# A change to a kernel

A Trainium2 kernel in raw Bass. Each change is traced through the code before it is run; then its result is given, and at the end why.

## The inputs

The reference program's inputs, by name, type and shape:

~~~text
L0_attn_x: float32 [2, 1024, 128]
L0_attn_Wq: float32 [128, 128]
L0_attn_Wk: float32 [128, 128]
L0_attn_Wv: float32 [128, 128]
L0_attn_Wo: float32 [128, 128]
L0_attn_Wd: float32 [1, 128]
L0_attn_bd: float32 [1]
L0_attn_out_scale: float32 [1]
L0_ffn_routers: float32 [4, 128, 16]
L0_ffn_W1: float32 [16, 128, 512]
L0_ffn_W2: float32 [16, 512, 128]
L1_attn_W_ctrl: float32 [128, 864]
L1_attn_b_ctrl: float32 [864]
L1_attn_W_block: float32 [64, 2, 2]
L1_attn_qconv_w: float32 [128, 4]
L1_attn_kconv_w: float32 [128, 4]
L1_attn_vconv_w: float32 [128, 4]
L1_attn_rms_m_w: float32 [8]
L1_attn_rms_v_w: float32 [128]
L1_attn_W_out: float32 [256, 128]
L1_attn_b_out: float32 [128]
L1_ffn_router_w: float32 [8, 128]
L1_ffn_router_b: float32 [8]
L1_ffn_expert_w: float32 [8, 128, 128]
L1_ffn_expert_b: float32 [8, 128]
~~~

## The kernel

This version passes the check below. Parts that the changes do not touch are left out, as marked.

~~~python
import math
import concourse.bass as bass
from concourse import mybir
from contextlib import ExitStack
F32 = mybir.dt.float32
BF16 = mybir.dt.bfloat16
I32 = mybir.dt.int32
ALU = mybir.AluOpType
ACT = mybir.ActivationFunctionType
AX_X = mybir.AxisListType.X
def build(nc, ins, out):
    x_in = ins["L0_attn_x"]
    B, S, D = x_in.shape
    P = 128
    N = B * S
    NT = N // P
    TB = S // P
    routers, W1, W2 = ins["L0_ffn_routers"], ins["L0_ffn_W1"], ins["L0_ffn_W2"]
    L, _, E = routers.shape
    FF = W1.shape[2]
    FC = FF // P
    NS = NT + E - 1
    SCALE = float(D) ** -0.5
    G = 4
    NG = NT // G
# ... lines 26 to 28 left out
    E1 = ins["L1_ffn_expert_w"].shape[0]
    HD = ins["L1_attn_rms_m_w"].shape[0]
    H = D // HD
# ... lines 32 to 34 left out
    OFF = [sum(sizes[:n]) for n in range(len(sizes) + 1)]
    C = N // P
    NC = S // C
# ... lines 38 to 43 stand in the diff
    y_dram = nc.dram_tensor("results", [N + NS * P, D], F32, kind="Internal")
    with ExitStack() as ctx:
        def sb(name, shape, dt=F32):
            return ctx.enter_context(nc.sbuf_tensor(name, shape, dt))
        def sem(name):
            return ctx.enter_context(nc.semaphore(name))
        PS = ctx.enter_context(nc.psum_tensor("PS", [P, 8, 512], F32))
        W1s = sb("W1s", [P, E * FF])
        W2s = sb("W2s", [P, E * FC * D])
        xres = sb("xres", [P, NT, D])
        xrow = sb("xrow", [P, NT, XW])
        xcur = xrow[:, :, 0:D]
        xT = sb("xT", [P, N])
        slotbuf = sb("slotbuf", [P, 4 * S])
# ... lines 58 to 60 left out
        vtok = sb("vtok", [P, NT, D])
# ... lines 62 to 64 left out
        ident = sb("ident", [P, P])
# ... lines 66 to 69 left out
        after = sb("after", [P, P])
# ... lines 71 to 79 left out
        wT = sb("wT", [P, 4, D])
# ... lines 81 to 85 left out
        ex = sb("ex", [P, NT, E])
        rt = sb("rt", [P, NT, E])
        hot = sb("hot", [P, NT, E], BF16)
        hotf = sb("hotf", [P, NT, E])
        mx = sb("mx", [P, NT])
        esum = sb("esum", [P, NT])
        wprob = sb("wprob", [P, NT])
        first = sb("first", [P, NT])
# ... lines 94 to 106 left out
        hTs = hbuf[:, 0:2 * FF].rearrange("p (b f) -> p b f", b=2)
        xring = hbuf[:, 2 * FF:2 * FF + R * XW].rearrange("p (r d) -> p r d", r=R)
# ... lines 109 to 114 stand in the diff
        ebias = ew_raw[:, 0:G, :]
        rw1 = sb("rw1", [P, E1])
# ... lines 117 to 122 left out
        ogbias = sb("ogbias", [P, D])
        obias = sb("obias", [P, D])
# ... lines 125 to 128 left out
        wmcol = sb("wmcol", [P, 1])
        wvcol = sb("wvcol", [P, 2])
# ... lines 131 to 149 stand in the diff
        pre = W1s[:, 0:3 * B * (K - 1 + S)].rearrange("p (n b t) -> p n b t", n=3, b=B)
        post = [u[4], u[5], u[6]]
        sqb = u[7]
        u0p, u1p = swt[:, 0, :], swt[:, 1, :]
        angp, kp, cosp = retT[:, :], dist[:, :], W1s[:, 7 * S:8 * S]
        sinp = kp
        mpl = slotbuf[:, :].rearrange("p (r i t) -> p r i t", r=2, i=2)
        zneg = hbuf[:, :].rearrange("p (r t) -> p r t", r=2)
# ... lines 158 to 161 left out
        xcur_f = xrow[:, :, :].rearrange("p t d -> p (t d)")[:, 0:N]
# ... lines 163 to 166 left out
        qeffT = u[4].rearrange("p (t c) -> p t c", t=C)
        olocT = swt[:, :, :].rearrange("p b (t c) -> p (b t) c", c=P)
        PT = qT[:, 0:S].rearrange("p (i c) -> p i c", i=HD)
        QT0 = kT[:, S:U]
        QT = qT[:, S:U].rearrange("p (j c) -> p j c", j=HD)
# ... lines 172 to 186 stand in the diff
        ld_w1 = sem("ld_w1")
# ... lines 188 to 192 left out
        pool_seq = sem("pool_seq")
        dve_seq = sem("dve_seq")
# ... lines 195 to 233 left out
        st_out = sem("st_out")
        ld_l1 = sem("ld_l1")
        ld_ebias = sem("ld_ebias")
        consts1 = sem("consts1")
# ... lines 238 to 243 left out
        pd_mm = sem("pd_mm")
        pd_ev = sem("pd_ev")
# ... lines 246 to 259 left out
        rT_ev = sem("rT_ev")
        trans_mm = sem("trans_mm")
        trans_ev = sem("trans_ev")
        bd_ready = sem("bd_ready")
        s0_ready = sem("s0_ready")
        scan_mm = [sem(f"scan_mm{b}") for b in range(B)]
        s_ready = [sem(f"s_ready{b}") for b in range(B)]
        bds_ready = sem("bds_ready")
        corr_mm = sem("corr_mm")
# ... lines 269 to 286 stand in the diff
        LD_L1 = 16 * (4 + 2 * 3 + 6 * B + HD + 4)
# ... lines 288 to 300 left out
        def _(sp):
# ... lines 302 to 342 left out
            for l in range(L):
                def load_tile(i, c):
# ... lines 345 to 351 left out
                    sp.dma_start(xring[:, r, :], src).then_inc(ld_tile[r], 16)
                sp.wait_ge(scattered, 16 * NT * (l + 1))
# ... lines 354 to 358 left out
                for r in range(R):
                    sp.wait_ge(y_put[r], 16 * USES[r] * (l + 1))
                for g in range(NG):
                    tt = slice(g * G, (g + 1) * G)
                    sp.dma_start(xcur[:, tt, :], y_tiles[:, tt, :]).then_inc(ld_tok[g], 16)
            sp.wait_ge(pads, 1)
            for t in range(G):
                sp.dma_start(ebias[32 * t:32 * t + E1, t, :], ins["L1_ffn_expert_b"][:, :]).then_inc(ld_ebias, 16)
            out_tiles = out.rearrange("b (t p) d -> p (b t) d", p=P)
            for g in range(NG):
                sp.wait_ge(x3_ready, g + 1)
                sp.dma_start(out_tiles[:, g * G:(g + 1) * G, :], xres[:, g * G:(g + 1) * G, :]).then_inc(st_out, 16)
            sp.wait_ge(st_out, 16 * NG)
        @block.gpsimd
        def _(pool):
            seq = [0]
            def step(ins_):
                seq[0] += 1
                ins_.then_inc(pool_seq, 1)
                pool.wait_ge(pool_seq, seq[0])
# ... lines 379 to 404 left out
            step(pool.affine_select(out=headsel[:, :], in_=headsel[:, :], compare_op=ALU.is_ge, fill=0.0,
                                    base=HD - 1, pattern=[[HD, H]], channel_multiplier=-1))
            step(pool.memset(headof[:, :], 0.0))
# ... lines 408 to 424 stand in the diff
                pool.wait_ge(pos_ready, l + 1)
# ... lines 426 to 448 left out
            pool.wait_ge(xt_tr, NG * (L + 1))
# ... lines 450 to 455 stand in the diff
                               ALU.mult).then_inc(bk_ready, 1)
            pool.wait_ge(pd_ev, 6 + 2 * NG)
            for t in range(C):
                pool.wait_ge(x_new, t + 1)
                if t >= 2:
# ... lines 461 to 473 stand in the diff
                    pool.tensor_tensor(BDS[:, g % 2, b, :, :].rearrange("p c (j h) -> p (c j) h", h=H),
                                       Sall[:, c0:c0 + CG, :].rearrange("p c j -> p (c j)").unsqueeze(2).to_broadcast([P, CG * HD, H]),
                                       headof[:, :].unsqueeze(1).to_broadcast([P, CG * HD, H]),
                                       ALU.mult).then_inc(bds_ready, 1)
        @block.vector
        def _(dve):
            seq = [0]
            def step(ins_):
                seq[0] += 1
                ins_.then_inc(dve_seq, 1)
                dve.wait_ge(dve_seq, seq[0])
# ... lines 485 to 641 left out
            def bank():
                dve.wait_ge(pd_mm, job[0] + 1)
                job[0] += 1
                return PS[:, 6 + (job[0] - 1) % 2, :]
# ... lines 646 to 657 left out
            dve.tensor_scalar(angp, angp, PI_DOWN, -PI_DOWN, ALU.min, ALU.max).then_inc(ang_red, 1)
            dve.wait_ge(ang_red, 1)
            def sumsq(n):
                dve.tensor_scalar(nvar[:, n, :], bank()[:, 0:C * H], 1e-12, None, ALU.add).then_inc(pd_ev, 1)
                dve.wait_ge(pd_ev, job[0])
# ... lines 663 to 666 left out
            for i in range(2):
                a, w = 2 * i, 2 * i + 1
                step(dve.tensor_scalar(mpl[:, 0, i, :], sinp, nwblk[:, w:w + 1], None, ALU.mult))
                step(dve.scalar_tensor_tensor(out=mpl[:, 0, i, :], in0=cosp, scalar=wblk[:, a:a + 1],
                                              in1=mpl[:, 0, i, :], op0=ALU.mult, op1=ALU.add))
                step(dve.tensor_tensor(mpl[:, 0, i, :], mpl[:, 0, i, :], u0p, ALU.mult))
# ... lines 673 to 679 stand in the diff
            dve.wait_ge(nrm_rec, 1)
            for n, dst in enumerate((Kc, Qc)):
                inv = nvar[:, n, :].rearrange("p (t h) -> p t h", t=C)
                for g in range(NG):
                    tt = slice(g * G, (g + 1) * G)
                    src = bank().rearrange("p (t h i) -> p t h i", t=G, h=H)
# ... lines 686 to 690 left out
                    o.then_inc(pd_ev, 1)
                    dve.wait_ge(pd_ev, job[0])
            dve.tensor_tensor(lg1[:, 0, :, :], bank()[:, 0:NT * E1].rearrange("p (t e) -> p t e", t=NT),
                              rb1[:, :].unsqueeze(1).to_broadcast([P, NT, E1]), ALU.add).then_inc(pd_ev, 1)
            dve.wait_ge(pd_ev, job[0])
            step(dve.tensor_reduce(mx[:, :], lg1[:, 0, :, :], AX_X, ALU.max))
            dve.tensor_tensor(lg1[:, 1, :, :], lg1[:, 0, :, :], mx[:, :].unsqueeze(2).to_broadcast([P, NT, E1]),
                              ALU.subtract).then_inc(sh1, 1)
# ... lines 699 to 703 left out
            step(dve.tensor_tensor(lg1[:, 0, :, :], lg1[:, 3, :, :], first[:, :].unsqueeze(2).to_broadcast([P, NT, E1]),
                                   ALU.is_equal))
# ... lines 706 to 711 stand in the diff
            dve.wait_ge(xstate0, 1)
            dve.wait_ge(bk_ready, 1)
            dve.wait_ge(pa_ev, PA_ALL)
            for t in range(C):
# ... lines 716 to 723 left out
                if t >= 2:
# ... lines 725 to 757 stand in the diff
                dve.tensor_copy(Sall[:, b * NC + 1, :], QT[:, :, b * NC]).then_inc(s_ready[b], 1)
            for c in range(1, NC - 1):
                for b in range(B):
# ... lines 761 to 828 stand in the diff
            act.activation(stat[:, 3, :], stat[:, 2, :], ACT.Sqrt).then_inc(ln_std, 1)
            def tokens_T(l):
                for g in range(NG):
                    act.wait_ge(xt_tr, l * NG + g + 1)
                    act.activation(xT[:, g * 512:(g + 1) * 512], PS[:, g % 2, :], ACT.Copy).then_inc(xt_ready, 1)
            def qkv():
                for n in range(3 * NG):
                    act.wait_ge(qkv_mm, n + 1)
                    bank = PS[:, 5 + n % 3, :]
# ... lines 838 to 942 left out
            def reads_evac(g):
                act.wait_ge(rT_mm, G * (g + 1))
                tt = slice(g * G, (g + 1) * G)
                act.activation(qeffT[:, tt, :].rearrange("p t c -> p (t c)"), PS[:, g % 2, :], ACT.Copy).then_inc(rT_ev, 1)
                act.activation(olocT[:, tt, :].rearrange("p t c -> p (t c)"), PS[:, 2 + g % 2, :], ACT.Copy).then_inc(rT_ev, 1)
            act.wait_ge(ab_ready, 1)
            act.wait_ge(xstate0, 1)
            for t in range(C):
                if t:
                    act.wait_ge(x_new, t)
                for h in range(H):
                    o = act.activation(aX[:, :, h, :], X[t % 2][:, :, h, :],
                                       ACT.Copy, scale=ab[:, t, h:h + 1])
# ... lines 956 to 961 stand in the diff
            for n in range(2):
# ... lines 963 to 966 left out
                trans_evac(4 + n, QT[:, 4 * n:4 * n + 4, :].rearrange("p i c -> p (i c)"))
# ... lines 968 to 974 stand in the diff
                for h in range(H):
# ... lines 976 to 990 stand in the diff
                for g in range(NG):
# ... lines 992 to 1140 left out
            def dbank():
                n = dj[0]
                dj[0] += 1
                pe.wait_ge(pd_ev, n - 1)
                return PS[:, 6 + n % 2, :]
# ... lines 1146 to 1204 left out
            m.then_inc(pd_mm, 1)
# ... lines 1206 to 1212 left out
            for t in range(C):
# ... lines 1214 to 1219 stand in the diff
                        m = pe.matmul(PS[:, 2 * n + g % 2, (t % G) * P:(t % G + 1) * P],
                                      qX[t % 2].rearrange("p c h i -> p (c h) i")[:, n * P:(n + 1) * P, i], ident[:, :],
# ... lines 1222 to 1228 stand in the diff
                    if n < 2:
                        src = x.rearrange("p c h i -> p (c h) i")[:, 0:P, n * 4 + i]
                    else:
# ... lines 1232 to 1310 stand in the diff
        "L1_attn_rms_v_w", "L1_attn_W_out", "L1_attn_b_out", "L1_ffn_router_w", "L1_ffn_router_b",
# ... lines 1312 to 1332 left out
~~~

## The check

Each version is built for the chip and then run in the instruction-level simulator with its race detector on. The run must end, and the outputs must be finite and agree with the reference within bounds. A version can fail by a data race, a semaphore race, a deadlock, NaN or inf, wrong values, a read of memory that it has not written, or a refusal by the build. The simulator fills memory that was never written with NaN and refuses most reads of bytes that still belong to an earlier tile.

## Change 1, to the kernel above

~~~diff
--- before.py
+++ after.py
@@ -38,6 +38,9 @@
     CG = 8
     VL = 32
     VC = S // VL
+    ORDER = (0, 2, 1, 3)
+    VSUM, VINV = 26, 33
+    VEARLY = 8
     assert B * NC == P and B * (D // 2) == P and OFF[-1] == NCTRL
     assert D == P and (NS - PRE) % R == 0 and PRE > R
     xs_dram = [nc.dram_tensor(f"sorted_x{l}", [NS * P, XW], F32, kind="Internal") for l in range(L)]
@@ -109,6 +112,7 @@
         yring = wdec[:, 0, 0:R * D].rearrange("p (r d) -> p r d", r=R)
         w1st = swt[:, 0, 0:2 * FF].rearrange("p (b f) -> p b f", b=2)
         w2st = swt[:, 1, 0:2 * FF].rearrange("p (b f) -> p b f", b=2)
+        selbuf = sb("selbuf", [P, NT * 32])
         wc = sb("wc", [P, NCTRL])
         ew_raw = sb("ew_raw", [P, E1, D])
         ewT = sb("ewT", [P, E1 * D])
@@ -131,19 +135,24 @@
         wo_m = sb("wo_m", [P, D])
         wo_v = sb("wo_v", [P, 2, D])
         headsel = sb("headsel", [P, H])
-        headmean = sb("headmean", [P, P])
+        headmean = sb("headmean", [P, H])
         headof = sb("headof", [P, H])
         perm = sb("perm", [P, P])
-        seqmean = sb("seqmean", [P, P])
+        mean_col = sb("mean_col", [P, 1])
+        eps_col = sb("eps_col", [P, 1])
+        ones_row = sb("ones_row", [1, P])
         abraw = sb("abraw", [P, C, 2 * H])
         ab = sb("ab", [P, C, 2 * H])
         nvar = wraw[:, :, :].rearrange("p (n m) d -> p n (m d)", n=2)
-        nstd = wT[:, :, :].rearrange("p (n m) d -> p n (m d)", n=2)
+        nstd = selbuf[:, :].rearrange("p (n m) -> p n m", n=2)
         pred = ex[:, :, :].rearrange("p t e -> p (t e)").rearrange("p (c h) -> p c h", h=H)
-        vtmp = wT[:, 0:3, :].rearrange("p n d -> p (n d)").rearrange("p (r i q) -> p r i q", r=2, i=2)
+        scratch = wT[:, :, :].rearrange("p n d -> p (n d)")
+        vprod = scratch[:, 0:8 * VC].rearrange("p (r i q c) -> p r i q c", r=2, i=2, q=2)
+        yprod = scratch[:, 8 * VC:12 * VC].rearrange("p (r i c) -> p r i c", r=2, i=2)
+        ysum = scratch[:, 12 * VC:14 * VC].rearrange("p (r c) -> p r c", r=2)
         y0 = sb("y0", [P, VC + 1, 2])
         lg1 = tcmpbuf[:, :].rearrange("p (n t e) -> p n t e", n=4, e=E1)
-        sel = sb("sel", [P, NT, 32])
+        sel = selbuf[:, :].rearrange("p (t e) -> p t e", t=NT)
         rev1 = rev[:, E - E1:E]
         U = 2 * S
         u = [W1s[:, n * U:(n + 1) * U] for n in range(4)] + [W2s[:, n * U:(n + 1) * U] for n in range(4)]
@@ -172,15 +181,17 @@
         Sall = kT[:, 0:S].rearrange("p (c j) -> p c j", j=HD)
         BD = W1s[:, 0:2 * U].rearrange("p (n b c m) -> p n b c m", n=2, b=B, c=CG)
         BDS = W1s[:, 2 * U:4 * U].rearrange("p (n b c m) -> p n b c m", n=2, b=B, c=CG)
-        Y = W2s[:, U:U + 6 * S].rearrange("p (t r q c) -> p t r q c", t=VL, r=2, q=3)
-        gate = vtok
-        oT = u[4]
+        gate = u[5].rearrange("p (t d) -> p t d", d=D)
+        vproj = u[6].rearrange("p (t d) -> p t d", d=D)
+        vT = zneg
+        vsq = slotbuf[:, 0:U].rearrange("p (r t) -> p r t", r=2)
+        vstd, vinv = mx, first
+        oT = u[7]
         osq = wdec[:, :, :].rearrange("p b t -> p (b t)")
-        orms = u[0]
+        ostd = ex[:, :, :].rearrange("p t e -> p (t e)")
+        oinv = rt[:, :, :].rearrange("p t e -> p (t e)")
+        oinvx = u[0]
         mT = u[1]
-        vT = u[2].rearrange("p (r t) -> p r t", r=2)
-        vsq = u[3].rearrange("p (r t) -> p r t", r=2)
-        vt4 = xcur_f.rearrange("p (r t) -> p r t", r=2)
         selT = abraw[:, :, :].rearrange("p t h -> p (t h)")
         ld_x = sem("ld_x")
         ld_small = sem("ld_small")
@@ -269,18 +280,29 @@
         y1_mm = sem("y1_mm")
         y1_ev = sem("y1_ev")
         o_ready = sem("o_ready")
+        planes_ready = sem("planes_ready")
+        vec_done = sem("vec_done")
+        y0_ready = sem("y0_ready")
+        v_ready = [sem(f"v_ready{r}") for r in range(2)]
+        vsq_ready = sem("vsq_ready")
+        vms_mm = sem("vms_mm")
+        vstd_ready = sem("vstd_ready")
+        vinv_ready = sem("vinv_ready")
+        vp_mm = sem("vp_mm")
+        vp_ev = sem("vp_ev")
+        gate_mm = sem("gate_mm")
+        gate_ev = sem("gate_ev")
+        eb_mm = sem("eb_mm")
+        eb_ev = sem("eb_ev")
+        bd_first = sem("bd_first")
+        bds_last = sem("bds_last")
         osq_ready = sem("osq_ready")
         oms_mm = sem("oms_mm")
-        oms_eps = sem("oms_eps")
-        orms_std = sem("orms_std")
+        ostd_ready = sem("ostd_ready")
+        oinv_ready = sem("oinv_ready")
+        oinvx_ready = sem("oinvx_ready")
+        oinv_tr = sem("oinv_tr")
         m_ready = sem("m_ready")
-        vsq_ready = sem("vsq_ready")
-        vsum = sem("vsum")
-        vms_mm = sem("vms_mm")
-        vms_eps = sem("vms_eps")
-        vrms_std = sem("vrms_std")
-        vn_ready = sem("vn_ready")
-        gate_ready = sem("gate_ready")
         out_mm = sem("out_mm")
         x3_ready = sem("x3_ready")
         block = ctx.enter_context(nc.Block())
@@ -408,17 +430,14 @@
             for i in range(HD):
                 step(pool.affine_select(out=headof[:, :], in_=headof[:, :], compare_op=ALU.not_equal, fill=1.0,
                                         base=-H * i, pattern=[[-1, H]], channel_multiplier=1))
-            step(pool.tensor_scalar(headmean[:, :].rearrange("p (i h) -> p i h", h=H),
-                                    headof[:, :].unsqueeze(1).to_broadcast([P, HD, H]), 1.0 / HD, None, ALU.mult))
+            step(pool.tensor_scalar(headmean[:, :], headof[:, :], 1.0 / HD, None, ALU.mult))
             step(pool.memset(perm[:, :], 0.0))
             perm3 = perm[:, :].rearrange("p (i h) -> p i h", h=H)
             step(pool.affine_select(out=perm3, in_=perm3, compare_op=ALU.not_equal, fill=1.0,
                                     base=0, pattern=[[-1, HD], [-HD, H]], channel_multiplier=1))
-            step(pool.memset(seqmean[:, :], 0.0))
-            for b in range(B):
-                half = slice(b * P // B, (b + 1) * P // B)
-                step(pool.memset(seqmean[half, half], 1.0 / D))
-            pool.memset(sel[:, :, :], 0.0).then_inc(consts1, 1)
+            step(pool.memset(mean_col[:, :], 1.0 / D))
+            step(pool.memset(eps_col[:, :], 1e-6))
+            pool.memset(ones_row[:, :], 1.0).then_inc(consts1, 1)
             pool.wait_ge(consts1, 1)
             for l in range(L):
                 pool.wait_ge(xs_cleared[l], 16)
@@ -450,6 +469,28 @@
             step(pool.memset(xcur_f, 0.0))
             pool.affine_select(out=X[0], in_=X[0], compare_op=ALU.not_equal, fill=1.0, base=0,
                                pattern=[[1, 2 * HD], [0, H], [-1, HD]], channel_multiplier=0).then_inc(xstate0, 1)
+            M4 = mpl.rearrange("p r i (c t) -> p r i c t", t=VL)
+            Z3 = zneg.rearrange("p r (c t) -> p r c t", t=VL)
+            def vec_step(t):
+                for r in range(2):
+                    seq[0] += 1
+                    pool.tensor_tensor(vprod[:, r, :, :, :], M4[:, r, :, :, t].unsqueeze(2).to_broadcast([P, 2, 2, VC]),
+                                       M4[:, :, :, :, t - 1], ALU.mult).then_inc(pool_seq, 1)
+                step(pool.tensor_tensor(yprod[:, :, :, :], M4[:, :, :, :, t],
+                                        Z3[:, :, :, t - 1].unsqueeze(1).to_broadcast([P, 2, 2, VC]), ALU.mult))
+                seq[0] += 1
+                pool.tensor_tensor(M4[:, :, :, :, t], vprod[:, :, 0, :, :], vprod[:, :, 1, :, :],
+                                   ALU.add).then_inc(pool_seq, 1)
+                step(pool.tensor_tensor(ysum[:, :, :], yprod[:, :, 0, :], yprod[:, :, 1, :], ALU.add))
+                o = pool.tensor_tensor(Z3[:, :, :, t], ysum[:, :, :], Z3[:, :, :, t], ALU.subtract)
+                if t < VL - 1:
+                    step(o)
+                else:
+                    o.then_inc(vec_done, 1)
+            pool.wait_ge(planes_ready, 1)
+            step(pool.tensor_scalar(Z3[:, :, :, 0], Z3[:, :, :, 0], -1.0, None, ALU.mult))
+            for t in range(1, VEARLY):
+                vec_step(t)
             pool.wait_ge(pd_ev, 6 + NG)
             pool.wait_ge(ab_ready, 1)
             pool.tensor_tensor(bKc, Kc, ab[:, :, H:2 * H].unsqueeze(3).to_broadcast([P, C, H, HD]),
@@ -461,13 +502,23 @@
                     pool.wait_ge(rT_mm, t - 1)
                 pool.tensor_tensor(qX[t % 2], X[(t + 1) % 2], Qc[:, t, :, :].unsqueeze(1).to_broadcast([P, 2 * HD, H, HD]),
                                    ALU.mult).then_inc(r_ready, 1)
+                for v in range(VEARLY + 2 * t, min(VL, VEARLY + 2 * t + 2)):
+                    vec_step(v)
             pool.wait_ge(r_ready, C)
             step(pool.memset(Sall[:, 0:1, :], 0.0))
             pool.memset(Sall[:, NC:NC + 1, :], 0.0).then_inc(s0_ready, 1)
             pool.wait_ge(s0_ready, 1)
-            for g in range(NC // CG):
+            pool.wait_ge(y0_ready, 1)
+            t4 = angp.rearrange("p (c t) -> p c t", t=VL)
+            for i in range(2):
+                step(pool.tensor_tensor(t4, M4[:, 0, i, :, :], y0[:, 0:VC, i].unsqueeze(2).to_broadcast([P, VC, VL]), ALU.mult))
+                o = pool.tensor_tensor(Z3[:, 0, :, :], Z3[:, 0, :, :], t4, ALU.add)
+                if i == 0:
+                    step(o)
+            o.then_inc(v_ready[0], 1)
+            for g in range(NC // CG - 1):
                 if g >= 2:
-                    pool.wait_ge(corr_mm, g - 1)
+                    pool.wait_ge(corr_mm, B * CG * (g - 1))
                 for b in range(B):
                     pool.wait_ge(s_ready[b], CG * (g + 1) - 1)
                     c0 = b * NC + g * CG
@@ -673,7 +724,11 @@
                 step(dve.tensor_scalar(mpl[:, 1, i, :], sinp, wblk[:, a:a + 1], None, ALU.mult))
                 step(dve.scalar_tensor_tensor(out=mpl[:, 1, i, :], in0=cosp, scalar=wblk[:, w:w + 1],
                                               in1=mpl[:, 1, i, :], op0=ALU.mult, op1=ALU.add))
-                step(dve.tensor_tensor(mpl[:, 1, i, :], mpl[:, 1, i, :], u1p, ALU.mult))
+                o = dve.tensor_tensor(mpl[:, 1, i, :], mpl[:, 1, i, :], u1p, ALU.mult)
+                if i == 0:
+                    step(o)
+            o.then_inc(planes_ready, 1)
+            dve.wait_ge(planes_ready, 1)
             sumsq(1)
             dve.wait_ge(nrm_std, 1)
             dve.reciprocal(nvar, nstd).then_inc(nrm_rec, 1)
@@ -706,6 +761,7 @@
             dve.wait_ge(ex1, 1)
             step(dve.tensor_reduce(esum[:, :], lg1[:, 2, :, :], AX_X, ALU.add))
             step(dve.reciprocal(wprob[:, :], esum[:, :]))
+            step(dve.memset(sel[:, :, :], 0.0))
             dve.tensor_tensor(sel[:, :, 0:E1], lg1[:, 0, :, :], wprob[:, :].unsqueeze(2).to_broadcast([P, NT, E1]),
                               ALU.mult).then_inc(sel_ready, 1)
             dve.wait_ge(sel_ready, 1)
@@ -725,33 +781,52 @@
                     dve.wait_ge(r_ready, t - 1)
                 dve.tensor_tensor(xn, aX, tmp, ALU.subtract).then_inc(x_new, 1)
                 dve.wait_ge(x_new, t + 1)
+            for g in range(NG):
+                tt = slice(g * G, (g + 1) * G)
+                dve.wait_ge(eb_mm, g + 1)
+                dve.tensor_tensor(xres[:, tt, :], xres[:, tt, :], PS[:, 2 * (g % 2), :].rearrange("p (t d) -> p t d", t=G),
+                                  ALU.add).then_inc(eb_ev, 1)
+            dve.wait_ge(eb_ev, NG)
+            dve.wait_ge(trans_ev, 2)
+            for b in range(B):
+                dve.tensor_tensor(BD[:, 0, b, :, :].rearrange("p c (i h) -> p c i h", h=H),
+                                  PT[:, :, b * NC:b * NC + CG].rearrange("p i c -> p c i").unsqueeze(3).to_broadcast([P, CG, HD, H]),
+                                  headof[:, :].unsqueeze(1).unsqueeze(1).to_broadcast([P, CG, HD, H]),
+                                  ALU.mult).then_inc(bd_first, 1)
             M4 = mpl.rearrange("p r i (c t) -> p r i c t", t=VL)
             Z3 = zneg.rearrange("p r (c t) -> p r c t", t=VL)
-            def vec_step(t):
-                if t == 0:
-                    for r in range(2):
-                        step(dve.tensor_copy(Y[:, 0, r, 0:2, :], M4[:, r, :, :, 0]))
-                    step(dve.tensor_scalar(Y[:, 0, :, 2, :], Z3[:, :, :, 0], -1.0, None, ALU.mult))
-                    return
-                for r in range(2):
-                    step(dve.tensor_tensor(vtmp[:, r, :, :].rearrange("p i (q c) -> p i q c", q=3),
-                                           M4[:, r, :, :, t].unsqueeze(2).to_broadcast([P, 2, 3, VC]),
-                                           Y[:, t - 1, :, :, :], ALU.mult))
-                step(dve.tensor_tensor(Y[:, t, :, :, :].rearrange("p r q c -> p r (q c)"),
-                                       vtmp[:, :, 0, :], vtmp[:, :, 1, :], ALU.add))
-                step(dve.tensor_tensor(Y[:, t, :, 2, :], Y[:, t, :, 2, :], Z3[:, :, :, t], ALU.subtract))
-            def expert_half(t, half):
-                if half == 0:
-                    dve.wait_ge(y1_mm, t + 1)
-                for e in range(half * E1 // 2, (half + 1) * E1 // 2):
-                    o = dve.scalar_tensor_tensor(out=xres[:, t, :], in0=PS[:, 6 + e * D // 512, e * D % 512:e * D % 512 + D],
-                                                 scalar=sel[:, t, e:e + 1], in1=xres[:, t, :],
-                                                 op0=ALU.mult, op1=ALU.add)
-                    if e < E1 - 1:
-                        step(o)
-                if half == 1:
+            dve.wait_ge(vec_done, 1)
+            step(dve.memset(y0[:, 0, :], 0.0))
+            for c in range(VC):
+                step(dve.scalar_tensor_tensor(out=y0[:, c + 1, :], in0=M4[:, :, 0, c, VL - 1], scalar=y0[:, c, 0:1],
+                                              in1=Z3[:, :, c, VL - 1], op0=ALU.mult, op1=ALU.add))
+                o = dve.scalar_tensor_tensor(out=y0[:, c + 1, :], in0=M4[:, :, 1, c, VL - 1], scalar=y0[:, c, 1:2],
+                                             in1=y0[:, c + 1, :], op0=ALU.mult, op1=ALU.add)
+                if c < VC - 1:
+                    step(o)
+            o.then_inc(y0_ready, 1)
+            dve.wait_ge(y0_ready, 1)
+            def vec_final(n):
+                t4 = sinp.rearrange("p (c t) -> p c t", t=VL)
+                if n % 2 == 0:
+                    step(dve.tensor_tensor(t4, M4[:, 1, n // 2, :, :],
+                                           y0[:, 0:VC, n // 2].unsqueeze(2).to_broadcast([P, VC, VL]), ALU.mult))
+                elif n == 1:
+                    step(dve.tensor_tensor(Z3[:, 1, :, :], Z3[:, 1, :, :], t4, ALU.add))
+                else:
+                    dve.tensor_tensor(Z3[:, 1, :, :], Z3[:, 1, :, :], t4, ALU.add).then_inc(v_ready[1], 1)
+            def expert_piece(n):
+                t, e = n // E1, n % E1
+                if n % 4 == 0:
+                    dve.wait_ge(y1_mm, n // 4 + 1)
+                o = dve.scalar_tensor_tensor(out=xres[:, t, :], in0=PS[:, 6 + e // 4, e % 4 * D:(e % 4 + 1) * D],
+                                             scalar=sel[:, t, e:e + 1], in1=xres[:, t, :],
+                                             op0=ALU.mult, op1=ALU.add)
+                if n % 4 < 3:
+                    step(o)
+                else:
                     o.then_inc(y1_ev, 1)
-                    dve.wait_ge(y1_ev, t + 1)
+                    dve.wait_ge(y1_ev, n // 4 + 1)
             dve.wait_ge(trans_ev, 6)
             dve.wait_ge(s0_ready, 1)
             for b in range(B):
@@ -761,68 +836,68 @@
                     dve.wait_ge(scan_mm[b], c)
                     dve.tensor_tensor(Sall[:, b * NC + c + 1, :], PS[:, 4 + b, 0:HD], QT[:, :, b * NC + c],
                                       ALU.add).then_inc(s_ready[b], 1)
-                if c <= VL:
-                    vec_step(c - 1)
-                elif (c - VL - 1) // 2 < NT:
-                    expert_half((c - VL - 1) // 2, (c - VL - 1) % 2)
-            for n in range(NC - 2 - VL, 2 * NT):
-                expert_half(n // 2, n % 2)
-            step(dve.memset(y0[:, 0, :], 0.0))
-            for c in range(VC):
-                step(dve.scalar_tensor_tensor(out=y0[:, c + 1, :], in0=Y[:, VL - 1, :, 0, c], scalar=y0[:, c, 0:1],
-                                              in1=Y[:, VL - 1, :, 2, c], op0=ALU.mult, op1=ALU.add))
-                step(dve.scalar_tensor_tensor(out=y0[:, c + 1, :], in0=Y[:, VL - 1, :, 1, c], scalar=y0[:, c, 1:2],
-                                              in1=y0[:, c + 1, :], op0=ALU.mult, op1=ALU.add))
-            dve.wait_ge(corr_mm, NC // CG)
-            for r in range(2):
-                vr = vT[:, r, :].rearrange("p (c t) -> p t c", t=VL)
-                t4 = vt4[:, r, :].rearrange("p (c t) -> p t c", t=VL)
-                for i in range(2):
-                    start = y0[:, 0:VC, i].unsqueeze(1).to_broadcast([P, VL, VC])
-                    step(dve.tensor_tensor(t4, Y[:, :, r, i, :], start, ALU.mult))
-                    step(dve.tensor_tensor(vr, t4, Y[:, :, r, 2, :] if i == 0 else vr, ALU.add))
-            for n in range(NG):
-                src = PS[:, n, :].rearrange("p (c t) -> p c t", t=C)
-                cc = slice(n * (P // NG), (n + 1) * (P // NG))
-                o = dve.tensor_tensor(oT[:, n * 512:(n + 1) * 512].rearrange("p (c t) -> p c t", t=C), src,
-                                      olocT[:, :, cc].rearrange("p t c -> p c t"), ALU.add)
-                if n < NG - 1:
-                    step(o)
-            o.then_inc(o_ready, 1)
-            dve.wait_ge(o_ready, 1)
-            for g in range(NG):
-                dve.tensor_tensor(gate[:, g * G:(g + 1) * G, :], bank().rearrange("p (t d) -> p t d", t=G),
-                                  ogbias[:, :].unsqueeze(1).to_broadcast([P, G, D]), ALU.add).then_inc(pd_ev, 1)
-                dve.wait_ge(pd_ev, job[0])
-            for g in range(NG):
-                tt = slice(g * G, (g + 1) * G)
-                dve.tensor_tensor(xres[:, tt, :], xres[:, tt, :], bank().rearrange("p (t d) -> p t d", t=G),
-                                  ALU.add).then_inc(pd_ev, 1)
-                dve.wait_ge(pd_ev, job[0])
-            dve.wait_ge(vsq_ready, 1)
-            dve.tensor_tensor(vsq[:, 0, :], vsq[:, 0, :], vsq[:, 1, :], ALU.add).then_inc(vsum, 1)
-            for n in range(2):
-                dve.wait_ge(vms_mm, n + 1)
-                dve.tensor_scalar(vt4[:, 0, n * 512:(n + 1) * 512], PS[:, 4 + n, :], 1e-6, None, ALU.add).then_inc(vms_eps, 1)
-            for n in range(NG):
-                dve.wait_ge(oms_mm, n + 1)
-                dve.tensor_scalar(orms[:, n * 512:(n + 1) * 512], PS[:, n, :], 1e-6, None, ALU.add).then_inc(oms_eps, 1)
-            dve.wait_ge(vrms_std, 1)
-            step(dve.reciprocal(vt4[:, 1, :], vt4[:, 1, :]))
-            step(dve.tensor_tensor(vT[:, 0, :], vT[:, 0, :], vt4[:, 1, :], ALU.mult))
-            dve.tensor_tensor(vT[:, 1, :], vT[:, 1, :], vt4[:, 1, :], ALU.mult).then_inc(vn_ready, 1)
-            dve.wait_ge(orms_std, 1)
-            step(dve.reciprocal(osq, osq))
-            dve.scalar_tensor_tensor(out=mT, in0=oT, scalar=wmcol[:, 0:1], in1=osq,
-                                     op0=ALU.mult, op1=ALU.mult).then_inc(m_ready, 1)
-            dve.wait_ge(gate_ready, 1)
-            for g in range(NG):
-                tt = slice(g * G, (g + 1) * G)
-                dve.wait_ge(out_mm, g + 1)
-                step(dve.tensor_tensor(xcur[:, tt, :], PS[:, 2 + g, :].rearrange("p (t d) -> p t d", t=G),
-                                       obias[:, :].unsqueeze(1).to_broadcast([P, G, D]), ALU.add))
+                    expert_piece(2 * (c - 1) + b)
+                if 2 <= c < 6:
+                    vec_final(c - 2)
+                if c == VINV:
+                    dve.wait_ge(vstd_ready, 1)
+                    dve.reciprocal(vinv[:, :], vstd[:, :]).then_inc(vinv_ready, 1)
+            g = NC // CG - 1
+            dve.wait_ge(corr_mm, B * CG * (g - 1))
+            for b in range(B):
+                dve.wait_ge(s_ready[b], NC - 1)
+                c0 = b * NC + g * CG
+                dve.tensor_tensor(BDS[:, g % 2, b, :, :].rearrange("p c (j h) -> p (c j) h", h=H),
+                                  Sall[:, c0:c0 + CG, :].rearrange("p c j -> p (c j)").unsqueeze(2).to_broadcast([P, CG * HD, H]),
+                                  headof[:, :].unsqueeze(1).to_broadcast([P, CG * HD, H]),
+                                  ALU.mult).then_inc(bds_last, 1)
+            for n in range(2 * (NC - 2), NT * E1):
+                expert_piece(n)
+            def reads(n):
+                half = ORDER[n]
+                dve.wait_ge(corr_mm, B * (NC // 2 if half % 2 == 0 else NC))
+                src = PS[:, half, :].rearrange("p (c t) -> p c t", t=C)
+                cc = slice(half * (P // NG), (half + 1) * (P // NG))
+                dve.tensor_tensor(oT[:, half * 512:(half + 1) * 512].rearrange("p (c t) -> p c t", t=C), src,
+                                  olocT[:, :, cc].rearrange("p t c -> p c t"), ALU.add).then_inc(o_ready, 1)
+            def lengths(n):
+                half = ORDER[n]
+                dve.wait_ge(ostd_ready, n + 1)
+                dve.reciprocal(oinv[:, half * G * H:(half + 1) * G * H],
+                               ostd[:, half * G * H:(half + 1) * G * H]).then_inc(oinv_ready, 1)
+            def normed(n):
+                half = ORDER[n]
+                dve.wait_ge(o_ready, n + 1)
+                dve.wait_ge(oinv_tr, n + 1)
+                cols = slice(half * 512, (half + 1) * 512)
+                dve.scalar_tensor_tensor(out=mT[:, cols], in0=oT[:, cols], scalar=wmcol[:, 0:1], in1=PS[:, 6 + n % 2, :],
+                                         op0=ALU.mult, op1=ALU.mult).then_inc(m_ready, 1)
+            def result(n):
+                half = ORDER[n]
+                tt = slice(half * G, (half + 1) * G)
+                dve.wait_ge(out_mm, n + 1)
+                dve.wait_ge(vp_ev, NG)
+                dve.wait_ge(gate_ev, NG)
+                step(dve.tensor_tensor(xcur[:, tt, :], PS[:, half, :].rearrange("p (t d) -> p t d", t=G),
+                                       vproj[:, tt, :], ALU.add))
                 step(dve.tensor_tensor(xcur[:, tt, :], xcur[:, tt, :], gate[:, tt, :], ALU.mult))
                 dve.tensor_tensor(xres[:, tt, :], xres[:, tt, :], xcur[:, tt, :], ALU.add).then_inc(x3_ready, 1)
+            reads(0)
+            reads(1)
+            lengths(0)
+            reads(2)
+            lengths(1)
+            reads(3)
+            normed(0)
+            lengths(2)
+            normed(1)
+            lengths(3)
+            result(0)
+            normed(2)
+            result(1)
+            normed(3)
+            result(2)
+            result(3)
         @block.scalar
         def _(act):
             act.wait_ge(ln_var, 1)
@@ -956,6 +1031,11 @@
                 o.then_inc(ax_ready, 1)
                 if t % G == 1 and t > G:
                     reads_evac(t // G - 1)
+                if 2 <= t < 2 + NG:
+                    g = t - 2
+                    act.wait_ge(gate_mm, g + 1)
+                    act.activation(gate[:, g * G:(g + 1) * G, :].rearrange("p t d -> p (t d)"), PS[:, 4 + g, :],
+                                   ACT.Sigmoid).then_inc(gate_ev, 1)
             def trans_evac(n, dst):
                 act.wait_ge(trans_mm, n + 1)
                 act.activation(dst, PS[:, (4, 5, 6, 7, 6, 7)[n], :], ACT.Copy).then_inc(trans_ev, 1)
@@ -968,7 +1048,15 @@
             reads_evac(NG - 1)
             act.wait_ge(trans_ev, 6)
             PTb = PT.rearrange("p i (b c) -> p b c i", b=B)
-            for g in range(NC // CG):
+            def vec_proj(half):
+                act.wait_ge(vp_mm, half + 1)
+                act.wait_ge(vinv_ready, 1)
+                g = ORDER[half]
+                for t in range(g * G, (g + 1) * G):
+                    o = act.activation(vproj[:, t, :], PS[:, 1 + half % 2 * 2, t % G * D:(t % G + 1) * D],
+                                       ACT.Copy, scale=vinv[:, t:t + 1])
+                o.then_inc(vp_ev, 1)
+            for g in range(1, NC // CG):
                 if g >= 2:
                     for b in range(B):
                         act.wait_ge(scan_mm[b], CG * (g - 1) - 1)
@@ -976,15 +1064,47 @@
                     o = act.activation(BD[:, g % 2, :, :, h::H], PTb[:, :, g * CG:(g + 1) * CG, :],
                                        ACT.Copy, scale=headof[:, h:h + 1])
                 o.then_inc(bd_ready, 1)
-            act.wait_ge(o_ready, 1)
-            act.activation(osq, oT, ACT.Square).then_inc(osq_ready, 1)
-            act.activation(vsq[:, :, :], vT[:, :, :], ACT.Square).then_inc(vsq_ready, 1)
-            act.wait_ge(pd_ev, 15 + NG)
-            act.activation(gate[:, :, :], gate[:, :, :], ACT.Sigmoid).then_inc(gate_ready, 1)
-            act.wait_ge(vms_eps, 2)
-            act.activation(vt4[:, 1, :], vt4[:, 0, :], ACT.Sqrt).then_inc(vrms_std, 1)
-            act.wait_ge(oms_eps, NG)
-            act.activation(osq, orms, ACT.Sqrt).then_inc(orms_std, 1)
+                if g == 3:
+                    for r in range(2):
+                        act.wait_ge(v_ready[r], 1)
+                        act.wait_ge(v_ready[1 - r], 1)
+                        act.activation(vsq[:, r, :], vT[:, r, :], ACT.Square).then_inc(vsq_ready, 1)
+                if g == 4:
+                    for b in range(B):
+                        act.wait_ge(vms_mm, b + 1)
+                        o = act.activation(vstd[:, b * TB:(b + 1) * TB], PS[:, 1 + 2 * b, 0:TB], ACT.Sqrt, bias=eps_col[:, 0:1])
+                    o.then_inc(vstd_ready, 1)
+                if g == 5 or g == 6:
+                    vec_proj(2 * (g - 5))
+                    vec_proj(2 * (g - 5) + 1)
+            def squares(n):
+                half = ORDER[n]
+                act.wait_ge(o_ready, n + 1)
+                act.activation(osq[:, half * 512:(half + 1) * 512], oT[:, half * 512:(half + 1) * 512],
+                               ACT.Square).then_inc(osq_ready, 1)
+            def roots(n):
+                half = ORDER[n]
+                act.wait_ge(oms_mm, n + 1)
+                act.activation(ostd[:, half * G * H:(half + 1) * G * H], PS[:, 4 + n % 2, 0:G * H], ACT.Sqrt,
+                               bias=eps_col[:, 0:1]).then_inc(ostd_ready, 1)
+            def spread(n):
+                half = ORDER[n]
+                act.wait_ge(oinv_ready, n + 1)
+                act.activation(oinvx[:, half * 512:(half + 1) * 512].rearrange("p (t j h) -> p t j h", j=HD, h=H),
+                               oinv[:, half * G * H:(half + 1) * G * H].rearrange("p (t h) -> p t h", h=H)
+                               .unsqueeze(2).to_broadcast([P, G, HD, H]), ACT.Copy).then_inc(oinvx_ready, 1)
+            squares(0)
+            roots(0)
+            squares(1)
+            spread(0)
+            roots(1)
+            squares(2)
+            spread(1)
+            roots(2)
+            squares(3)
+            spread(2)
+            roots(3)
+            spread(3)
         @block.tensor
         def _(pe):
             def tokens_T(l):
@@ -1214,6 +1334,14 @@
                 g = t // G
                 if t % G == 0 and g >= 2:
                     pe.wait_ge(rT_ev, 2 * (g - 1))
+                if t < NG:
+                    for n in range(G):
+                        tt = t * G + n
+                        pe.matmul(PS[:, 4 + t, n * D:(n + 1) * D], xT[:, tt * P:(tt + 1) * P], wc[:, OFF[8]:OFF[9]],
+                                  start=True, stop=False)
+                        m = pe.matmul(PS[:, 4 + t, n * D:(n + 1) * D], ones_row[0:1, :], ogbias[0:1, :],
+                                      start=False, stop=True)
+                    m.then_inc(gate_mm, 1)
                 pe.wait_ge(r_ready, t + 1)
                 for n in range(2):
                     for i in range(HD):
@@ -1222,7 +1350,7 @@
                                       start=(i == 0), stop=(i == HD - 1))
                 m.then_inc(rT_mm, 1)
             pe.wait_ge(x_new, C)
-            pe.wait_ge(pd_ev, dj[0])
+            pe.wait_ge(gate_ev, NG)
             for n in range(4):
                 for i in range(4):
                     x = X[C % 2]
@@ -1232,79 +1360,136 @@
                         src = x[:, HD + (n - 2) * 4 + i, :, :].rearrange("p h i -> p (h i)")
                     m = pe.transpose(PS[:, 4 + n, i * P:(i + 1) * P], src, ident[:, :])
                 m.then_inc(trans_mm, 1)
+            def expert_bias(g):
+                if g == 0:
+                    pe.wait_ge(ld_ebias, 16 * G)
+                    pe.wait_ge(rT_ev, 2 * (NG - 1))
+                if g >= 2:
+                    pe.wait_ge(eb_ev, g - 1)
+                pe.matmul(PS[:, 2 * (g % 2), :], selT[:, g * P:(g + 1) * P], ebias.rearrange("p t o -> p (t o)"),
+                          start=True, stop=True).then_inc(eb_mm, 1)
+            def expert_piece(n):
+                t, e = n // E1, n % E1
+                if n % 4 == 0 and n >= 8:
+                    pe.wait_ge(y1_ev, n // 4 - 1)
+                m = pe.matmul(PS[:, 6 + e // 4, e % 4 * D:(e % 4 + 1) * D], xT[:, t * P:(t + 1) * P],
+                              ewT[:, e * D:(e + 1) * D], start=True, stop=True)
+                if n % 4 == 3:
+                    m.then_inc(y1_mm, 1)
+            def correct(b, c):
+                g = c // CG
+                if c == 0 and b == 0:
+                    pe.wait_ge(rT_ev, 2 * NG)
+                    pe.wait_ge(eb_ev, NG)
+                if c == NC // 2 and b == 0:
+                    pe.wait_ge(vp_ev, NG)
+                if c % CG == 0:
+                    if g < NC // CG - 1:
+                        pe.wait_ge(bds_ready, B * g + b + 1)
+                    else:
+                        pe.wait_ge(bds_last, b + 1)
+                ch = b * NC + c
+                pe.matmul(PS[:, ch // 32, (ch % 32) * C:(ch % 32 + 1) * C], BDS[:, g % 2, b, c % CG, :],
+                          qeffT[:, :, ch], start=True, stop=True).then_inc(corr_mm, 1)
+            def vec_squares():
+                pe.wait_ge(vsq_ready, 2)
+                for b in range(B):
+                    half = slice(b * 64, (b + 1) * 64)
+                    for t in range(TB):
+                        for r in range(2):
+                            m = pe.matmul(PS[:, 1 + 2 * b, t:t + 1], vsq[half, r, t * P:(t + 1) * P], mean_col[half, :],
+                                          start=(r == 0), stop=(r == 1))
+                    m.then_inc(vms_mm, 1)
+            def vec_proj(n):
+                if n == 0:
+                    pe.wait_ge(vstd_ready, 1)
+                if n >= 2:
+                    pe.wait_ge(vp_ev, n - 1)
+                b = n % 2
+                half = slice(b * 64, (b + 1) * 64)
+                for t in range(G):
+                    tb = ORDER[n] % 2 * G + t
+                    for r in range(2):
+                        m = pe.matmul(PS[:, 1 + 2 * b, t * D:(t + 1) * D], vT[half, r, tb * P:(tb + 1) * P], wo_v[half, r, :],
+                                      start=(r == 0), stop=(r == 1))
+                m.then_inc(vp_mm, 1)
+            expert_bias(0)
+            expert_bias(1)
             for n in range(2):
                 pe.wait_ge(trans_ev, 3 + n)
                 pe.matmul(PS[:, 6 + n, :], perm[:, :], QT0[:, n * 512:(n + 1) * 512],
                           start=True, stop=True).then_inc(trans_mm, 1)
+            expert_bias(2)
+            expert_bias(3)
             pe.wait_ge(trans_ev, 6)
-            def experts(t):
-                if t:
-                    pe.wait_ge(y1_ev, t)
-                for n in range(E1 * D // 512):
-                    m = pe.matmul(PS[:, 6 + n, :], xT[:, t * P:(t + 1) * P], ewT[:, n * 512:(n + 1) * 512],
-                                  start=True, stop=True)
-                m.then_inc(y1_mm, 1)
-            def correct(g):
-                if g == 0:
-                    pe.wait_ge(rT_ev, 2 * NG)
-                pe.wait_ge(bds_ready, B * (g + 1))
-                for b in range(B):
-                    for c in range(CG):
-                        ch = b * NC + g * CG + c
-                        m = pe.matmul(PS[:, ch // 32, (ch % 32) * C:(ch % 32 + 1) * C], BDS[:, g % 2, b, c, :],
-                                      qeffT[:, :, ch], start=True, stop=True)
-                m.then_inc(corr_mm, 1)
+            for n in range(4):
+                expert_piece(n)
             for c in range(1, NC - 1):
-                if c % CG == 0 or c == 1:
-                    pe.wait_ge(bd_ready, c // CG + 1)
+                if c == 1:
+                    pe.wait_ge(bd_first, B)
+                elif c % CG == 0:
+                    pe.wait_ge(bd_ready, c // CG)
                 for b in range(B):
                     pe.wait_ge(s_ready[b], c)
                     pe.matmul(PS[:, 4 + b, 0:HD], BD[:, (c // CG) % 2, b, c % CG, :], Sall[:, b * NC + c, :],
                               start=True, stop=True).then_inc(scan_mm[b], 1)
-                if c % CG == CG - 1 and c >= 2 * CG - 1:
-                    correct(c // CG - 1)
-                if c >= VL and (c - VL) % 2 == 0:
-                    experts((c - VL) // 2)
-            for t in range((NC - 2 - VL) // 2 + 1, NT):
-                experts(t)
+                    n = 2 * (c - 1) + b + 4
+                    if n < NT * E1:
+                        expert_piece(n)
+                    if c >= 2 * CG:
+                        correct(b, c - 2 * CG)
+                if c == VSUM:
+                    vec_squares()
+                if VINV <= c < VINV + 2:
+                    vec_proj(c - VINV)
+                if VINV + CG <= c < VINV + CG + 2:
+                    vec_proj(c - VINV - CG + 2)
+            for c in range(NC - 1 - 2 * CG, NC):
+                for b in range(B):
+                    correct(b, c)
             for b in range(B):
                 pe.wait_ge(s_ready[b], NC - 1)
-            for g in range((NC - 2) // CG - 0 if (NC - 2) % CG == CG - 1 else (NC - 2) // CG - 1, NC // CG):
-                correct(g)
-            pe.wait_ge(y1_ev, NT)
-            for g in range(NG):
-                o = dbank()
+            pe.wait_ge(y1_ev, NT * E1 // 4)
+            def mean_squares(n):
+                half = ORDER[n]
+                pe.wait_ge(osq_ready, n + 1)
+                if n >= 2:
+                    pe.wait_ge(ostd_ready, n - 1)
                 for t in range(G):
-                    tt = g * G + t
-                    m = pe.matmul(o[:, t * P:(t + 1) * P], xT[:, tt * P:(tt + 1) * P], wc[:, OFF[8]:OFF[9]],
+                    tt = half * G + t
+                    m = pe.matmul(PS[:, 4 + n % 2, t * H:(t + 1) * H], osq[:, tt * P:(tt + 1) * P], headmean[:, :],
                                   start=True, stop=True)
-                m.then_inc(pd_mm, 1)
-            for g in range(NG):
-                o = dbank()
-                if g == 0:
-                    pe.wait_ge(ld_ebias, 16 * G)
-                pe.matmul(o, selT[:, g * P:(g + 1) * P], ebias.rearrange("p t o -> p (t o)"),
-                          start=True, stop=True).then_inc(pd_mm, 1)
-            pe.wait_ge(vsum, 1)
-            for n in range(2):
-                pe.matmul(PS[:, 4 + n, :], seqmean[:, :], vsq[:, 0, n * 512:(n + 1) * 512],
-                          start=True, stop=True).then_inc(vms_mm, 1)
-            pe.wait_ge(osq_ready, 1)
-            for n in range(NG):
-                pe.matmul(PS[:, n, :], headmean[:, :], osq[:, n * 512:(n + 1) * 512],
-                          start=True, stop=True).then_inc(oms_mm, 1)
-            pe.wait_ge(vn_ready, 1)
-            pe.wait_ge(m_ready, 1)
-            for g in range(NG):
+                m.then_inc(oms_mm, 1)
+            def turn(n):
+                half = ORDER[n]
+                pe.wait_ge(oinvx_ready, n + 1)
+                if n >= 2:
+                    pe.wait_ge(m_ready, n - 1)
                 for t in range(G):
-                    tt = g * G + t
-                    b, tb = tt // TB, tt % TB
-                    half = slice(b * 64, (b + 1) * 64)
-                    o = PS[:, 2 + g, t * D:(t + 1) * D]
+                    tt = half * G + t
+                    m = pe.transpose(PS[:, 6 + n % 2, t * P:(t + 1) * P], oinvx[:, tt * P:(tt + 1) * P], ident[:, :])
+                m.then_inc(oinv_tr, 1)
+            def project(n):
+                half = ORDER[n]
+                pe.wait_ge(m_ready, n + 1)
+                for t in range(G):
+                    tt = half * G + t
+                    o = PS[:, half, t * D:(t + 1) * D]
                     pe.matmul(o, mT[:, tt * P:(tt + 1) * P], wo_m[:, :], start=True, stop=False)
-                    for r in range(2):
-                        m = pe.matmul(o, vT[half, r, tb * P:(tb + 1) * P], wo_v[half, r, :], start=False, stop=(r == 1))
+                    m = pe.matmul(o, ones_row[0:1, :], obias[0:1, :], start=False, stop=True)
                 m.then_inc(out_mm, 1)
+            mean_squares(0)
+            mean_squares(1)
+            turn(0)
+            mean_squares(2)
+            turn(1)
+            project(0)
+            mean_squares(3)
+            turn(2)
+            project(1)
+            turn(3)
+            project(2)
+            project(3)
 _INS = ["L0_attn_x", "L0_attn_Wq", "L0_attn_Wk", "L0_attn_Wv", "L0_attn_Wo", "L0_attn_Wd", "L0_attn_bd",
         "L0_attn_out_scale", "L0_ffn_routers", "L0_ffn_W1", "L0_ffn_W2", "L1_attn_W_ctrl", "L1_attn_b_ctrl",
         "L1_attn_W_block", "L1_attn_qconv_w", "L1_attn_kconv_w", "L1_attn_vconv_w", "L1_attn_rms_m_w",
~~~

### Trace

1. Hunks in order.
   - Constants: `ORDER = (0, 2, 1, 3)`, VSUM, VINV, VEARLY.
   - Buffers: `selbuf` added and shared by `nstd` and `sel`. `headmean` shrinks to [P, H]. `mean_col`, `eps_col` and `ones_row` are new. `scratch` lies on wT. `gate`, `vproj`, `oT` move to u[5], u[6], u[7]; `oinvx`, `mT` to u[0], u[1]; `vsq` to slotbuf; `ostd`, `oinv` to ex and rt.
   - Semaphores: a new set for planes, v, gate, expert bias and output.
   - GpSimd: constants, `vec_step`, final v for r=0, BDS for groups 0..6.
   - VectorE: `planes_ready`, sel memset, expert bias, first BD, y0, expert pieces, last BDS, pipelined tail in ORDER.
   - ScalarE: gate sigmoid, vsq, vstd, vproj, squares/roots/spread.
   - TensorE: gate, expert bias, pieces, per-chunk correct, tail in ORDER.
   - No hunk touches the sync queue.

2. Sizes. `B * NC == P` and `B * (D // 2) == P` give B=2, NC=64; C=16, S=1024, N=2048, NT=16, NG=4. The old expert loop used `E1 * D // 512` banks from 6 and 7, so E1=8. H=16 and HD=8 fit `HD*H=128`. `scratch` uses 14*32=448 of 512 columns, and `nstd` 2*256=512 of selbuf.

3. GpSimd recurrence. Each of the two vprod ops increments `pool_seq`, then a step on yprod waits for all three. M4[t] is overwritten only after that, so yprod read the old value. The ysum step covers the M4 write, and Z3[t] = ysum - Z3[t] undoes the stored minus sign. Trips: v=1..7 early, then t=0 gives 8,9 and t=11 gives 30,31, whose last op raises `vec_done`. The Trainium skill (GPSIMD engine) says consecutive Pool instructions do not order the cores; these waits supply that order. Whether `planes_ready` also orders the writer of zneg rests on left-out lines.

4. Gate banks. PE writes `PS[:, 4 + t, ...]` at t=0..3. At t=2 it has passed `r_ready` 2, hence x_new 2, so VectorE has evacuated all its pd jobs in banks 6 and 7. Banks 4 and 5 at t=0,1 depend on waits in lines 1206 to 1212, left out. Bias groups in one bank run start then stop one after another, so a later bit clear harms nothing finished.

5. Expert bias uses banks 0 and 2 after `rT_ev` 6, when reads group 2 has been evacuated; group 3 sits in banks 1 and 3. The `eb_ev` wait of g-1 frees the bank for g=2,3.

6. Expert pieces: group k=n//4 uses bank 6+k%2 and waits `y1_ev` k-1, which is the evacuation of group k-2. PE reaches n=127 at c=62,b=1; VectorE reaches 123 there and finishes 124..127. Total y1_ev is 32, matching `NT * E1 // 4`. PE at c=3 needs VectorE's piece 3 at c=2, whose scan is already issued: no cycle.

7. Correct: order is c then b, one increment each. BDS group g needs slot g-2 read through chunk 8(g-1)-1, i.e. 16(g-1) increments, as waited. The last group waits 96, reached at c=47 after the scan loop. Halves 0 and 2 need c<32, i.e. 64 increments. These counts close.

8. v path: vsq overwrites mpl row r=0, and ScalarE waits both `v_ready` first. PE at c=26 uses banks 1 and 3 while correct writes banks 0 and 2; correct at c=32 waits `vp_ev` NG. vec_proj 0,1 run at c=33,34 and 2,3 at c=41,42; the ScalarE blocks at g=5 and g=6 evacuate them after giving bd_ready. No cycle here.

9. Tail order on VectorE: reads 0, reads 1, lengths 0, reads 2, lengths 1, reads 3, normed 0, and so on. lengths(2) needs roots(2), which needs mean_squares(2), after turn(0) on PE; turn(0) needs spread(0), which needs lengths(0). normed(3) needs turn(3), which needs m_ready 2. The sequence can advance to the end.

10. Output: `result(n)` works on `half = ORDER[n]` and ends with `xres[:, tt, :] ... .then_inc(x3_ready, 1)`. Counts: 1 after half 0, 2 after half 2, 3 after half 1, 4 after half 3. Does the store follow that order?

11. The unchanged store is `sp.wait_ge(x3_ready, g + 1)` and then `sp.dma_start(out_tiles[:, g * G:(g + 1) * G, :], xres[:, g * G:(g + 1) * G, :])`. For g=0, count 1 means tiles 0..3 are final. For g=1, count 2 releases a read of xres tiles 4..7, while count 2 reports tiles 8..11. Tiles 4..7 are written by result(2), which raises the count to 3.

12. Can another line order them? After result(1), VectorE runs normed(3) and result(2). result(2) waits `out_mm` 3, `vp_ev` and `gate_ev`; none follows the DMA, and `st_out` is waited on only by sync. So the DMA read of tiles 4..7 and the VectorE write of them are unordered. g=2 at count 3 and g=3 at count 4 are covered. The Trainium skill (architecture page) says engines run in parallel and synchronise only through semaphores, so nothing implicit helps.

13. Weighing: the unproven points in steps 3 and 4 hang on unseen lines. The store of group 1 is printed in full and has no ordering on any schedule. Were the race not reported, tiles 4..7 would probably leave without the attention term and the values would be wrong. The forecast is that the race detector reports the store's read of xres against result(2)'s write.

Verdict before the run: it fails with a data race (chance of passing: 4 in 100).

### Result

The version failed with a data race.

~~~text
RaceCondition: Single-core race (core 0)
WRITE(xres) without proper synchronization with prior op READ(xres) that updates st_out to 32, but this WRITE only waited on st_out >= 0. The prior op is SDMA packets on HWDGE queue of SP (qSPDynamicHW) engines 0,1,2,3,4,5,6,7,8,9,10,11,12,13,14,15 (#198 on engine 0).
Prior Instruction I-476 :  SP DMACopy wait:S[x3_ready]>=2 out=[dt.float32@out_0_dram_set+65536:[[128, 128], [16384, 4], [1, 128]]] in=[dt.float32@xres_set+512:[[2048, 128], [128, 4], [1, 128]]] queue=qSPDynamicHW mode=Copy oob_is_err=True cce_op=AluOpType.bypass single_packet=False ant_dge_precooked=True  update:S[st_out]+=16
Current Instruction I-4329 : DVE TensorTensor wait:S[dve_seq]>=401 out=[dt.float32@xres_set+512:[[2048, 128], [1, 512]]] in=[dt.float32@xres_set+512:[[2048, 128], [1, 512]], dt.float32@xrow_set+520:[[2080, 128], [130, 4], [1, 128]]] op=AluOpType.add  update:S[x3_ready]++1
~~~

## Trying a fix

Steps 10 and 11 found it: I-476, waiting for `x3_ready`>=2, reads `xres` at offset 512 = `G * D`, tile 4, which I-4329 in `result(2)` writes. The store must take its group from `ORDER`, as the increments do; only its printed loop assumes ascending groups.

~~~diff
--- before.py
+++ after.py
@@ -388,6 +388,6 @@
                 sp.dma_start(ebias[32 * t:32 * t + E1, t, :], ins["L1_ffn_expert_b"][:, :]).then_inc(ld_ebias, 16)
             out_tiles = out.rearrange("b (t p) d -> p (b t) d", p=P)
-            for g in range(NG):
-                sp.wait_ge(x3_ready, g + 1)
+            for n, g in enumerate(ORDER):
+                sp.wait_ge(x3_ready, n + 1)
                 sp.dma_start(out_tiles[:, g * G:(g + 1) * G, :], xres[:, g * G:(g + 1) * G, :]).then_inc(st_out, 16)
             sp.wait_ge(st_out, 16 * NG)
~~~

Counts 1 to 4 now release groups 0, 2, 1 and 3, each after the last write of its own tiles. All four groups are still stored once, and `st_out` still ends at 16 * NG. No wait is added, so no new cycle arises. The remaining risk is a second fault that the race hid, in the banks or the left-out waits of steps 3 and 4; the printed counts close, so a pass is likely. Chance of passing: 88 in 100.

The patched version passed the check.

The pass confirms that with `enumerate(ORDER)` every store waits for its own group, and it shows no second fault behind the race; the patched version was not run on a chip. The patch cures the fault and adds no wait: four stores stay, still ending at 16 * NG. Nothing of the change is given up, since the reordered tail stays whole. No other printed place needs mending.

## Why change 1 failed

The deciding rule comes from the code: a count on `x3_ready` says how many results are done, not which tiles are. In the passing kernel VectorE's last loop, `for g in range(NG):`, raised it for the groups in the order 0, 1, 2, 3, so `g + 1` named the right group.

A chip is harmed too (not run): by the Trainium skill (architecture page) engines synchronise only through semaphores, so the store can copy tiles 4..7 before their last addition.

The trace in hindsight. The forecast was right, by the right cause; steps 10 to 12 decided it. One slip lies in step 1: "`oinvx`, `mT` to u[0], u[1]" has `mT` moving, yet `mT = u[1]` stands unchanged; `vproj`, `oinvx`, `ostd` and `oinv` in the same list are new names, not moved ones. The other counts recompute, among them 96 increments for the last group and pieces 124..127. Steps 3 and 4 left zneg's writer and banks 4 and 5 to unseen lines; the patched version differs from the failing one in the store alone and passed, so the simulator has no objection there. That settles nothing about a chip. The wrong values in step 13 were not tested by any run.

To carry over. When a change reorders the producer of a counted semaphore, check each consumer, untouched ones in other queues included, for a loop that still takes the count as the index of the piece that is ready.
